# A change to a kernel

A Trainium2 kernel in Tile for eight cores. Each change is traced through the code before it is run; then its result is given, and at the end why.

## The inputs

From the reference program:

~~~python
kernel_name = 'mk_seq_postln_d1_jaxref_r4_b77ff8'
~~~

The reference program's inputs, by name, type and shape, before any split over the cores:

~~~text
L0_attn_x: bfloat16 [4, 1024, 256]
L0_attn_W_in: bfloat16 [256, 1160]
L0_attn_conv_w: bfloat16 [640, 4]
L0_attn_conv_b: bfloat16 [640]
L0_attn_dt_bias: bfloat16 [8]
L0_attn_A_log: bfloat16 [8]
L0_attn_D: bfloat16 [8]
L0_attn_norm_w: bfloat16 [512]
L0_attn_W_out: bfloat16 [512, 256]
L0_ffn_sg: bfloat16 [704, 256]
L0_ffn_su: bfloat16 [704, 256]
L0_ffn_sd: bfloat16 [256, 704]
L0_ffn_rg: bfloat16 [7, 704, 256]
L0_ffn_ru: bfloat16 [7, 704, 256]
L0_ffn_rd: bfloat16 [7, 256, 704]
L0_ffn_wr: bfloat16 [7, 256]
L0_ffn_rb: bfloat16 [7]
~~~

## The kernel

This version passes the check below. Parts that the changes do not touch are left out, as marked.

~~~python
import contextlib
import concourse.bass as bass
import concourse.tile as tile
from concourse import mybir
from concourse.dve_ops import TENSOR_MUL_SAT
from concourse.replica_groups import PhysicalAddress, get_dma_mask_from_physical, logical_to_physical_core_id
F32 = mybir.dt.float32
BF = mybir.dt.bfloat16
I32 = mybir.dt.int32
U32 = mybir.dt.uint32
ACT = mybir.ActivationFunctionType
ALU = mybir.AluOpType
GROUPS = [list(range(8))]
def input_shard_spec():
    return {}
def kernel(tc, ins, outs):
    nc = tc.nc
    V, S, G, T, SP = nc.vector, nc.scalar, nc.gpsimd, nc.tensor, nc.sync
    out = outs[0]
    x_d = ins["L0_attn_x"][:, :, :].flatten_outer_dims()
    with tc.sbuf_pool(name="glob", bufs=1) as gp, tc.psum_pool(name="ps", bufs=1) as pp, contextlib.ExitStack() as stack:
        mstack = contextlib.ExitStack()
        cp = mstack.enter_context(tc.sbuf_pool(name="const", bufs=1))
        bp = mstack.enter_context(tc.sbuf_pool(name="big", bufs=1))
        wp = mstack.enter_context(tc.sbuf_pool(name="work", bufs=2))
        def mm_ps(shape=(128, 512), dt=F32, name="mm"):
            return pp.tile(list(shape), dt, name=name, tag="mm", bufs=4)
        def tp_ps(shape=(128, 512), dt=BF, name="tp"):
            return pp.tile(list(shape), dt, name=name, tag="tp", bufs=2)
        def d_ps(shape=(128, 1024), dt=F32, name="dps"):
            return pp.tile(list(shape), dt, name=name, tag="d", bufs=1)
        mhalf = gp.tile([128, 1], F32, name="mhalf")
        def rsq(dst, src):
            t = wp.tile([128, 1], F32, name="rsqt")
            G.tensor_scalar(out=t[:], in0=src, scalar1=1e-5, scalar2=None, op0=ALU.add)
            G.tensor_tensor(out=dst[:], in0=t[:], in1=mhalf[:], op=ALU.pow)
        ET = mybir.EngineType
        stack.enter_context(contextlib.nullcontext())
        ordered = contextlib.ExitStack()
        ordered.enter_context(tc.manual_schedule(engines={ET.PE, ET.Activation, ET.DVE, ET.Pool}))
        idb = gp.tile([128, 128], BF, name="idb")
        G.memset(idb[:], 1.0)
        G.affine_select(out=idb[:], in_=idb[:], pattern=[[-1, 128]], base=0, channel_multiplier=1, compare_op=ALU.is_equal, fill=0.0)
        cbr = cp.tile([128, 640], BF, name="cbr")
        V.memset(cbr[:], 0.0)
        S.preload_act_table_set("natural_log_exp_and_others")
        pid_sp = SP.partition_id()
        cw = cp.tile([128, 5, 4], BF, name="cw")
        S.dma_start(out=cw[:], in_=ins["L0_attn_conv_w"][:, :].rearrange("(t p) k -> p t k", p=128))
        W = bp.tile([128, 2, 1160], BF, name="W")
        Win = ins["L0_attn_W_in"][:, :].rearrange("(k p) n -> p k n", p=128)
        S.dma_start(out=W[:, :, 512:1160], in_=Win[:, :, 512:1160])
        dtb8 = cp.tile([128, 8], BF, name="dtb8")
        S.dma_start(out=dtb8[:], in_=ins["L0_attn_dt_bias"][:].partition_broadcast(128))
        xt = bp.tile([128, 4, 256], BF, name="xt")
        SP.dma_start(out=xt[:], in_=x_d[bass.ds(pid_sp * 512, 512), :].rearrange("(c p) d -> p c d", p=128))
        hal = cp.tile([3, 256], BF, name="hal")
        hb = (pid_sp // 2) * 1024 + (pid_sp % 2) * 509
        SP.dma_start(out=hal[:], in_=x_d[bass.ds(hb, 3), :])
        pidi = cp.tile([128, 1], U32, name="pidi")
        SP.dma_start(out=pidi[:], in_=nc.partition_id_tensor[:, :].partition_broadcast(128))
        alog = cp.tile([128, 8], BF, name="alog")
        SP.dma_start(out=alog[:], in_=ins["L0_attn_A_log"][:].partition_broadcast(128))
        SP.dma_start(out=cbr[0:1, :], in_=ins["L0_attn_conv_b"][:].unsqueeze(0))
        D8 = cp.tile([128, 8], BF, name="D8")
        SP.dma_start(out=D8[:], in_=ins["L0_attn_D"][:].partition_broadcast(128))
        egu = [gp.tile([128, 8, 1408], BF, name=f"egu{k}") for k in range(2)]
        edn = gp.tile([128, 8, 1536], BF, name="edn")
        hall = gp.tile([128, 8, 256], BF, name="hall")
        SP.dma_start(out=W[:, :, 0:512], in_=Win[:, :, 0:512])
        nas = [bp.tile([128, 2, 1536], BF, name=f"na{i}") for i in range(3)]
# ... lines 72 to 74 left out
        shared = [ins[k] for k in ("L0_ffn_sg", "L0_ffn_su", "L0_ffn_sd")]
        def own_load(i, a, dst, part):
            if i == 2:
                SP.dma_start(out=dst.rearrange("p (k i) -> p k i", k=2)[:, :, 0:704], in_=a.rearrange("(k p) i -> p k i", p=128))
            elif part == 0:
                SP.dma_start(out=dst.rearrange("p (t h) -> p t h", t=6)[:, 0:5, :], in_=a[0:640, :].rearrange("(t p) h -> p t h", p=128))
            else:
                SP.dma_start(out=dst.rearrange("p (t h) -> p t h", t=6)[0:64, 5, :], in_=a[640:704, :])
        order = [(0, 0), (1, 0), (0, 1), (1, 1), (2, 0)]
        for i, part in order:
            own_load(i, shared[i], nas[i][:, 0, :], part)
        for i, part in order:
            own_load(i, routed[i], nas[i][:, bass.ds(d7, 1), :].squeeze(1), part)
        ga, ua = (nas[i][:, 0, :].rearrange("p (t h) -> p t h", t=6) for i in range(2))
        da = nas[2][:, 0, :].rearrange("p (k i) -> p k i", k=2)
        Wo = bp.tile([128, 4, 256], BF, name="Wo")
        SP.dma_start(out=Wo[:], in_=ins["L0_attn_W_out"][:, :].rearrange("(k p) n -> p k n", p=128))
        nw = cp.tile([128, 4], BF, name="nw")
        SP.dma_start(out=nw[:], in_=ins["L0_attn_norm_w"][:].rearrange("(k p) -> p k", p=128))
        V.memset(mhalf[:], -0.5)
        onesb = gp.tile([128, 128], BF, name="onesb")
        V.memset(onesb[:], 1.0)
        rb8 = gp.tile([128, 8], BF, name="rb8")
        V.memset(rb8[:], -1e30)
        SP.dma_start(out=rb8[:, 0:7], in_=ins["L0_ffn_rb"][:].partition_broadcast(128))
        wr = gp.tile([128, 256], BF, name="wr")
        V.memset(wr[:], 0.0)
        SP.dma_start(out=wr[0:7, :], in_=ins["L0_ffn_wr"][:, :])
        pio = cp.tile([128, 1], I32, name="pio")
        G.iota(pio[:], pattern=[[0, 1]], base=0, channel_multiplier=1)
        iof = gp.tile([128, 8], F32, name="iof")
        G.iota(iof[:], pattern=[[1, 8]], base=0, channel_multiplier=0, allow_small_or_imprecise_dtypes=True)
        hio3 = cp.tile([128, 8, 128], BF, name="hio")
        hio = hio3[:]
        G.iota(hio, pattern=[[1, 8], [0, 128]], base=0, channel_multiplier=0, allow_small_or_imprecise_dtypes=True)
        mgu = [gp.tile([128, 11, 128], BF, name=f"mgu{k}") for k in range(2)]
        mdn = gp.tile([128, 6, 256], BF, name="mdn")
        G.memset(mdn[64:128, 5, :], 0.0)
        idf = cp.tile([128, 128], F32, name="idf")
        G.tensor_copy(out=idf[:], in_=idb[:])
        e127 = cp.tile([128, 128], F32, name="e127")
        G.memset(e127[:], 1.0)
        G.affine_select(out=e127[:], in_=e127[:], pattern=[[0, 128]], base=-127, channel_multiplier=1, compare_op=ALU.is_equal, fill=0.0)
        maskt = cp.tile([128, 4, 128], BF, name="maskt")
        G.memset(maskt[:], 0.0)
        G.affine_select(out=maskt[:], in_=maskt[:], pattern=[[0, 4], [1, 128]], base=0, channel_multiplier=-1, compare_op=ALU.is_ge, fill=-1e38)
        pb = cp.tile([128, 7], I32, name="pb")
        sh_and = dict(op0=ALU.arith_shift_right, op1=ALU.bitwise_and)
        V.tensor_scalar(out=pb[:, 0:1], in0=pio[:], scalar1=7, scalar2=None, op0=ALU.bitwise_and)
        V.tensor_scalar(out=pb[:, 1:2], in0=pio[:], scalar1=3, scalar2=3, **sh_and)
        V.tensor_scalar(out=pb[:, 2:3], in0=pio[:], scalar1=5, scalar2=None, op0=ALU.arith_shift_right)
        V.tensor_scalar(out=pb[:, 3:4], in0=pio[:], scalar1=3, scalar2=None, op0=ALU.bitwise_and)
        V.tensor_scalar(out=pb[:, 4:5], in0=pio[:], scalar1=3, scalar2=1, **sh_and)
        V.tensor_scalar(out=pb[:, 5:6], in0=pio[:], scalar1=4, scalar2=1, **sh_and)
        V.tensor_scalar(out=pb[:, 6:7], in0=pio[:], scalar1=2, scalar2=1, **sh_and)
        pf = cp.tile([128, 7], F32, name="pf")
        V.tensor_copy(out=pf[:], in_=pb[:])
        mO, m23 = pf[:, 4:5], pf[:, 5:6]
        pinv = cp.tile([128, 2], F32, name="pinv")
        V.tensor_scalar(out=pinv[:], in0=pf[:, 4:6], scalar1=-1.0, scalar2=1.0, op0=ALU.mult, op1=ALU.add)
        mE, m01 = pinv[:, 0:1], pinv[:, 1:2]
        qs = cp.tile([128, 2], F32, name="qs")
        V.scalar_tensor_tensor(out=qs[:, 0:1], in0=pf[:, 2:3], scalar=2.0, in1=pf[:, 6:7], op0=ALU.mult, op1=ALU.add)
        V.scalar_tensor_tensor(out=qs[:, 1:2], in0=pf[:, 1:2], scalar=-100.0, in1=qs[:, 0:1], op0=ALU.mult, op1=ALU.add)
        m4 = cp.tile([128, 4], F32, name="m4")
        chm = cp.tile([128, 4], F32, name="chm")
        chA = cp.tile([128, 4], F32, name="chA")
        chB = cp.tile([128, 4], F32, name="chB")
        V.tensor_scalar(out=m4[:], in0=iof[:, 0:4], scalar1=pf[:, 3:4], scalar2=None, op0=ALU.is_equal)
        V.tensor_scalar(out=chm[:], in0=iof[:, 0:4], scalar1=pf[:, 2:3], scalar2=None, op0=ALU.is_equal)
        V.tensor_scalar(out=chA[:], in0=chm[:], scalar1=m23, scalar2=-1.0, op0=ALU.mult, op1=ALU.mult)
        V.tensor_scalar(out=chB[:], in0=chm[:], scalar1=m01, scalar2=None, op0=ALU.mult)
        d8 = cp.tile([128, 8], F32, name="d8")
        V.tensor_scalar(out=d8[:], in0=iof[:], scalar1=pf[:, 0:1], scalar2=None, op0=ALU.is_equal)
        xT = bp.tile([128, 2, 516], BF, name="xT")
# ... lines 150 to 152 left out
        cwf = cp.tile([128, 5, 4], F32, name="cwf")
        V.tensor_copy(out=cwf[:], in_=cw[:])
        dg = bp.tile([128, 5, 4, 128], BF, name="dg")
        def diag(ts, eng):
            for t in ts:
                for k in range(4):
                    if eng is S:
                        S.activation(out=dg[:, t, k, :], in_=idb[:], func=ACT.Copy, scale=cwf[:, t, k:k + 1])
                    else:
                        eng.tensor_scalar(out=dg[:, t, k, :], in0=idb[:], scalar1=cwf[:, t, k:k + 1], scalar2=None, op0=ALU.mult)
# ... lines 163 to 165 left out
        Wdt = cp.tile([128, 2, 4, 8], BF, name="Wdt")
        for kt in range(2):
            V.tensor_copy(out=Wdt[:, kt], in_=W[:, kt, 1152:1160].unsqueeze(1).to_broadcast([128, 4, 8]))
        for kt in range(2):
# ... lines 170 to 177 left out
        t8 = cp.tile([128, 8], F32, name="t8")
        dtb = cp.tile([128, 1], F32, name="dtb")
        V.tensor_tensor(out=t8[:], in0=d8[:], in1=dtb8[:], op=ALU.mult)
        V.reduce_sum(out=dtb[:], in_=t8[:], axis=mybir.AxisListType.X)
        pidh = cp.tile([128, 1], I32, name="pidh")
        half = cp.tile([128, 1], F32, name="half")
        hm = cp.tile([3, 256], BF, name="hm")
        ph = tp_ps(shape=(128, 2, 4), name="htp")
        V.tensor_scalar(out=pidh[:], in0=pidi[:].bitcast(I32), scalar1=1, scalar2=None, op0=ALU.bitwise_and)
        V.tensor_copy(out=half[:], in_=pidh[:])
        V.tensor_scalar(out=hm[:], in0=hal[:], scalar1=half[0:3, :], scalar2=None, op0=ALU.mult)
        def ct(name, dt=F32):
            return cp.tile([128, 128], dt, name=name)
        Xc = bp.tile([128, 5, 516], BF, name="Xc")
        def inproj_ch(t):
            px = mm_ps(name="pxc")
            for kt in range(2):
                T.matmul(px[:], lhsT=W[:, kt, 512 + 128 * t:640 + 128 * t], rhs=xT[:, kt, 3:515], start=(kt == 0), stop=(kt == 1))
            if t not in (2, 3):
                S.activation(out=Xc[:, t, 3:515], in_=px[:], func=ACT.Copy)
            return px
        av = ct("av")
        S.activation(out=av[:], in_=pdt[:], func=ACT.Abs, bias=dtb[:])
        vp = ct("vp")
        V.tensor_scalar(out=vp[:], in0=pdt[:], scalar1=dtb[:], scalar2=0.0, op0=ALU.add, op1=ALU.max)
        ee = ct("ee")
        S.activation(out=ee[:], in_=av[:], func=ACT.Exp, scale=-1.0)
        lnw = ct("lnw")
        S.activation(out=lnw[:], in_=ee[:], func=ACT.Ln, bias=1.0)
        t8b = cp.tile([128, 8], F32, name="t8b")
        alg = cp.tile([128, 1], F32, name="alg")
        V.tensor_tensor(out=t8b[:], in0=d8[:], in1=alog[:], op=ALU.mult)
        V.reduce_sum(out=alg[:], in_=t8b[:], axis=mybir.AxisListType.X)
        eA = cp.tile([128, 1], F32, name="eA")
        S.activation(out=eA[:], in_=alg[:], func=ACT.Exp)
        inproj_ch(4)
        inproj_ch(0)
        for kt in range(2):
            T.transpose(ph[:, kt, 0:3], hm[:, kt * 128:(kt + 1) * 128], idb[0:3, 0:3])
        V.tensor_copy(out=xT[:, :, 0:3], in_=ph[:, :, 0:3])
# ... lines 218 to 224 left out
        ue = ct("ue")
        V.tensor_scalar(out=ue[:], in0=ee[:], scalar1=-0.5, scalar2=1.0, op0=ALU.mult, op1=ALU.add)
        V.tensor_mul(out=ue[:], in0=ue[:], in1=ee[:])
        V.tensor_max(out=ue[:], in0=ue[:], in1=lnw[:])
        dt = ct("dt")
        V.tensor_add(out=dt[:], in0=ue[:], in1=vp[:])
        cum = ct("cum")
        V.tensor_tensor_scan(out=cum[:], data0=dt[:], data1=vp[:], initial=0.0, op0=ALU.add, op1=ALU.max)
        negA = cp.tile([128, 1], F32, name="negA")
        V.tensor_scalar(out=negA[:], in0=eA[:], scalar1=-1.0, scalar2=None, op0=ALU.mult)
        cend = cp.tile([128, 1], F32, name="cend")
        V.tensor_scalar(out=cend[:], in0=cum[:, 127:128], scalar1=negA[:], scalar2=None, op0=ALU.mult)
        ec = ct("ec")
        S.activation(out=ec[:], in_=cum[:], func=ACT.Exp, scale=negA[:])
        dec = ct("dec")
        S.activation(out=dec[:], in_=cum[:], func=ACT.Exp, scale=eA[:], bias=cend[:])
        S.preload_act_table_set("silu_and_others")
        V.tensor_copy(out=Xc[:, :, 0:3], in_=phx[:, :, 0:3])
        V.tensor_copy(out=Xc[:, 2, 3:515], in_=pxc2[:])
        V.tensor_copy(out=Xc[:, 3, 3:515], in_=pxc3[:])
        rm = cp.tile([128, 4], F32, name="rm")
        V.tensor_scalar(out=rm[:], in0=iof[:, 0:4], scalar1=pf[:, 1:2], scalar2=None, op0=ALU.is_equal)
        t4 = ct("t4")
        V.tensor_scalar(out=t4[:], in0=dt[:], scalar1=rm[:, 1:2], scalar2=None, op0=ALU.mult)
        V.scalar_tensor_tensor(out=t4[:], in0=ec[:], scalar=rm[:, 0:1], in1=t4[:], op0=ALU.mult, op1=ALU.add)
        V.tensor_mul(out=dec[:], in0=dec[:], in1=dt[:])
        V.scalar_tensor_tensor(out=t4[:], in0=dec[:], scalar=rm[:, 2:3], in1=t4[:], op0=ALU.mult, op1=ALU.add)
        tm = cp.tile([128, 4, 4, 8], F32, name="tm")
        cd = cp.tile([128, 4, 4], F32, name="cd")
        cpd = cp.tile([128, 4, 4], F32, name="cpd")
        def wtrans(dst, blocks, eng):
            ps = mm_ps(shape=(128, 1024), dt=BF, name="wtp")
            off = 0
            np_ = 128
            for (a, n) in blocks:
                kk, mp = a.shape[0], a.shape[1]
                np_ = min(np_, mp)
                T.transpose(ps[0:mp, off:off + n], a, idb[0:kk, 0:kk])
                off += n
            if eng is S:
                S.activation(out=dst, in_=ps[0:np_, 0:off], func=ACT.Copy)
            else:
                V.tensor_copy(out=dst, in_=ps[0:np_, 0:off])
        def wtrans_gu(kt, e0, e1):
            hs = slice(kt * 128, kt * 128 + 128)
            wtrans(mgu[kt][:, 0:8, :].rearrange("p a b -> p (a b)"), [(w[:, j, hs], 128) for j in range(4) for w in (ga, ua)], e0)
            wtrans(mgu[kt][:, 8:11, :].rearrange("p a b -> p (a b)"), [(w[:, 4, hs], 128) for w in (ga, ua)] + [(w[0:64, 5, hs], 64) for w in (ga, ua)], e1)
        def wtrans_dn():
            wtrans(mdn[:, 0:4, :].rearrange("p a b -> p (a b)"), [(da[:, k, i * 128:(i + 1) * 128], 128) for i in range(4) for k in (0, 1)], V)
            wtrans(mdn[:, 4, :], [(da[:, k, 512:640], 128) for k in (0, 1)], V)
            wtrans(mdn[0:64, 5, :], [(da[:, k, 640:704], 128) for k in (0, 1)], V)
        zs = bp.tile([128, 4, 512], BF, name="zs")
        xs = bp.tile([128, 4, 512], BF, name="xs")
        pc4 = bp.tile([128, 4, 4, 128], BF, name="pc4")
        bcs, cT, gsb, bT = pc4[:, 0], pc4[:, 1], pc4[:, 2], pc4[0:64, 3]
        xdt = bp.tile([128, 4, 512], BF, name="xdt")
        xw = bp.tile([128, 4, 512], BF, name="xw")
        hl = bp.tile([128, 4, 256], F32, name="hl")
        hbuf = bp.tile([128, 256], BF, name="hbuf")
        cTs = bp.tile([128, 4, 4, 128], BF, name="cTs")
        Mt = bp.tile([128, 4, 8, 128], BF, name="Mt")
        Ms = [Mt[:, c] for c in range(4)]
        def conv(c, mid=None):
            pbc = tp_ps(shape=(128, 128), dt=F32, name="pbc")
            T.matmul(pbc[:], lhsT=onesb[:], rhs=cbr[:, 512:640], start=True, stop=False)
            for k in range(4):
                T.matmul(pbc[:], lhsT=Xc[:, 4, 128 * c + k:128 * c + k + 128], rhs=dg[:, 4, k, :], start=False, stop=(k == 3))
            px = mm_ps(name="px")
            T.matmul(px[:], lhsT=onesb[:], rhs=cbr[:, 0:512], start=True, stop=False, skip_group_check=True)
            for t in range(4):
                if t == 2 and mid:
                    mid()
                for k in range(4):
                    T.matmul(px[:, 128 * t:128 * t + 128], lhsT=Xc[:, t, 128 * c + k:128 * c + k + 128], rhs=dg[:, t, k, :], start=False, stop=(k == 3), skip_group_check=True)
            S.activation(out=bcs[:, c, :], in_=pbc[:], func=ACT.Silu)
            S.activation(out=xs[:, c, :], in_=px[:], func=ACT.Silu)
        def zproj(c):
            pz = mm_ps(name="pz")
            for kt in range(2):
                T.matmul(pz[:], lhsT=xT[:, kt, 3 + 128 * c:131 + 128 * c], rhs=W[:, kt, 0:512], start=(kt == 0), stop=(kt == 1))
            S.activation(out=zs[:, c, :], in_=pz[:], func=ACT.Silu)
        def decay(c):
            halves = [d_ps()] if c % 2 == 0 else [mm_ps(name="dm0"), mm_ps(name="dm1")]
            for hh in range(2):
                o = halves[0][:, hh * 512:hh * 512 + 512] if c % 2 == 0 else halves[hh][:]
                T.matmul(o, lhsT=lhc[:, c, :], rhs=rhD[:, 4 * hh:4 * hh + 4, :].rearrange("p a b -> p (a b)"), start=True, stop=False)
                T.matmul(o, lhsT=idb[:], rhs=maskt[:].rearrange("p a b -> p (a b)"), start=False, stop=True)
            for i, t in enumerate(halves):
                w = 1024 // len(halves)
                S.activation(out=Ms[c].rearrange("p h t -> p (h t)")[:, i * w:(i + 1) * w], in_=t[:], func=ACT.Exp)
        def mulM(c):
            V.tensor_tensor(out=Ms[c], in0=Ms[c], in1=gsb[:, c, :].unsqueeze(1).to_broadcast([128, 8, 128]), op=ALU.mult)
        def post1(c):
            pb_ = tp_ps(shape=(128, 128), name="bctp")
            T.transpose(pb_[:], bcs[:, c, :], idb[:])
            V.tensor_copy(out=bT[:, c, :], in_=pb_[0:64, :])
            V.tensor_copy(out=cT[0:64, c, :], in_=pb_[64:128, :])
            V.tensor_copy(out=cT[64:128, c, :], in_=pb_[64:128, :])
        def state(c):
            pst = mm_ps(shape=(128, 256), name="pst")
            T.matmul(pst[0:64, :], lhsT=bcs[:, c, 0:64], rhs=xw[:, c, 0:256], start=True, stop=True)
            T.matmul(pst[64:128, :], lhsT=bcs[:, c, 0:64], rhs=xw[:, c, 256:512], start=True, stop=True)
            if c == 0:
                V.tensor_copy(out=hl[:, 1, :], in_=pst[:])
            else:
                hv = wp.tile([128, 256], F32, name="hv")
                V.tensor_tensor(out=hv[:].rearrange("p (h d) -> p h d", h=4), in0=hl[:, c, :].rearrange("p (h d) -> p h d", h=4), in1=cd[:, c, :].unsqueeze(2).to_broadcast([128, 4, 64]), op=ALU.mult)
                V.tensor_tensor(out=(hl[:, c + 1, :] if c < 3 else hbuf[:]), in0=hv[:], in1=pst[:], op=ALU.add)
        def scores(c):
            pg = tp_ps(shape=(128, 128), dt=F32, name="pg")
            T.matmul(pg[:], lhsT=bT[:, c, :], rhs=cT[0:64, c, :], start=True, stop=True)
            V.tensor_copy(out=gsb[:, c, :], in_=pg[:])
        def scaled_c(c):
            pe_ = mm_ps(name="pec")
            T.matmul(pe_[:], lhsT=selE[:, 2 * c:2 * c + 2, :].rearrange("p a b -> p (a b)"), rhs=ecd[:].rearrange("p a b -> p (a b)"), start=True, stop=True)
            V.tensor_tensor(out=cTs[:, c], in0=pe_[:].rearrange("p (h t) -> p h t", h=4), in1=cT[:, c, :].unsqueeze(1).to_broadcast([128, 4, 128]), op=ALU.mult)
        def xwt(c):
            G.tensor_tensor(out=xw[:, c, :].rearrange("p (h d) -> p h d", h=8), in0=xs[:, c, :].rearrange("p (h d) -> p h d", h=8), in1=tm[:, c, 2, :].unsqueeze(2).to_broadcast([128, 8, 64]), op=ALU.mult)
        hcs = xT[:].rearrange("p k n -> p (k n)")[:, 0:1024].rearrange("p (c n) -> p c n", c=4)
        def hstart(c):
            if c == 0:
                V.tensor_scalar(out=hcs[:, 0, :], in0=hall[:, bass.ds((pid_v // 2) * 2, 1), :].squeeze(1), scalar1=half[:], scalar2=None, op0=ALU.mult)
                return
            hv2 = wp.tile([128, 256], F32, name="hv")
            eng = V if c == 1 else G
            eng.tensor_tensor(out=hv2[:].rearrange("p (h d) -> p h d", h=4), in0=hcs[:, 0, :].rearrange("p (h d) -> p h d", h=4), in1=cpd[:, c, :].unsqueeze(2).to_broadcast([128, 4, 64]), op=ALU.mult)
            eng.tensor_tensor(out=hcs[:, c, :], in0=hv2[:], in1=hl[:, c, :], op=ALU.add)
        def wt1():
            wtrans_gu(1, S, S)
            return cc.remote_dma_broadcast_einops(egu[1][:], mgu[1][:].rearrange("p a b -> p (a b)"), remote_sem=cc.sems[1], **bc)
        def wt2():
            return cc.remote_dma_broadcast_einops(edn[:], mdn[:].rearrange("p a b -> p (a b)"), remote_sem=cc.sems[2], **bc)
        ecd = cp.tile([128, 4, 128], BF, name="ecd")
        selE = cp.tile([128, 8, 64], BF, name="selE")
        delta = cp.tile([128, 8, 128], BF, name="delta")
        rhD = delta
        lhc = cp.tile([128, 4, 128], BF, name="lhc")
        hi, lo, pc, vr = (ct(n, BF) for n in ("hi", "lo", "pc", "vr"))
        dd_ = cp.tile([128, 8, 128], BF, name="ddiag")
        nwf = cp.tile([128, 4], F32, name="nwf")
        Wos = Wo
        G.tensor_scalar(out=delta[:], in0=hio, scalar1=pf[:, 0:1], scalar2=None, op0=ALU.is_equal)
        G.tensor_tensor(out=dd_[:], in0=idb[:].unsqueeze(1).to_broadcast([128, 8, 128]), in1=D8[:].unsqueeze(2).to_broadcast([128, 8, 128]), op=ALU.mult)
# ... lines 368 to 370 left out
        def xdtt(c):
            G.tensor_tensor(out=xdt[:, c, :].rearrange("p (h d) -> p h d", h=8), in0=xs[:, c, :].rearrange("p (h d) -> p h d", h=8), in1=tm[:, c, 1, :].unsqueeze(2).to_broadcast([128, 8, 64]), op=ALU.mult)
        def tmT():
            ptm = mm_ps(shape=(128, 128), name="ptm")
            T.transpose(ptm[:], t4[:], idf[:])
            V.tensor_copy(out=tm[:].rearrange("p c r h -> p (c r h)"), in_=ptm[:])
# ... lines 377 to 379 left out
        V.tensor_scalar(out=hi[:], in0=cum[:], scalar1=negA[:], scalar2=None, op0=ALU.mult)
        V.scalar_tensor_tensor(out=lo[:], in0=cum[:], scalar=negA[:], in1=hi[:], op0=ALU.mult, op1=ALU.subtract)
        V.tensor_scalar(out=pc[:], in0=hi[:], scalar1=mE, scalar2=None, op0=ALU.mult)
        V.scalar_tensor_tensor(out=pc[:], in0=lo[:], scalar=mO, in1=pc[:], op0=ALU.mult, op1=ALU.add)
        V.tensor_scalar(out=vr[:], in0=pc[:], scalar1=m01, scalar2=m23, op0=ALU.mult, op1=ALU.add)
        V.tensor_tensor(out=rhD[:], in0=delta[:], in1=vr[:].unsqueeze(1).to_broadcast([128, 8, 128]), op=ALU.mult)
# ... lines 386 to 392 left out
        V.tensor_copy(out=cd[0:64], in_=pcd3[0:64, :, 0:4])
        V.tensor_copy(out=cd[64:128], in_=pcd3[64:128, :, 4:8])
        for c in range(4):
            V.tensor_scalar(out=lhc[:, c, :], in0=pc[:], scalar1=chA[:, c:c + 1], scalar2=chB[:, c:c + 1], op0=ALU.mult, op1=ALU.add)
        pid_v = V.partition_id()
        V.tensor_copy(out=cpd[:, 1, :], in_=cd[:, 0, :])
        V.tensor_mul(out=cpd[:, 2, :], in0=cpd[:, 1, :], in1=cd[:, 1, :])
        V.tensor_mul(out=cpd[:, 3, :], in0=cpd[:, 2, :], in1=cd[:, 2, :])
        V.tensor_scalar(out=selE[:], in0=hio[:, :, 0:64], scalar1=qs[:, 1:2], scalar2=None, op0=ALU.is_equal)
        xwt(2)
        conv(3)
# ... lines 404 to 413 left out
        zproj(3)
        S.preload_act_table_set("natural_log_exp_and_others")
        state(3)
        n2 = cc.remote_dma_broadcast_einops(hall[:], hbuf[:], remote_sem=cc.sems[3], **bc)
# ... lines 418 to 423 left out
        G.tensor_tensor(out=Wos[:], in0=Wo[:], in1=nw[:].unsqueeze(2).to_broadcast([128, 4, 256]), op=ALU.mult)
# ... lines 425 to 430 left out
        mulM(0)
        post1(2)
        post1(3)
        decay(2)
        scores(2)
        scaled_c(2)
        decay(3)
        mulM(1)
        hstart(0)
        scores(3)
        scaled_c(3)
        n4 = wt1()
        S.preload_act_table_set("silu_and_others")
        x1f = gp.tile([128, 4, 256], F32, name="x1f")
        x1b = gp.tile([128, 4, 256], BF, name="x1b")
        x1l = W[:].rearrange("p k n -> p (k n)")[:, 1024:2048].rearrange("p (c n) -> p c n", c=4)
        x1T = gp.tile([128, 2, 512], BF, name="x1T")
        x1lT = W[:].rearrange("p k n -> p (k n)")[:, 0:1024].rearrange("p (k n) -> p k n", k=2)
        yzs = [None] * 4
        pys = [None] * 4
        rss = [None] * 4
        yTs = [None] * 4
        def y_a(c):
            pt = None
            if c % 2 == 1:
                pt = d_ps(shape=(128, 2, 512), name="py")
                ptv = [pt[:, hh, 0:256] for hh in range(2)]
            else:
                ptv = [mm_ps(shape=(128, 256), name=f"pyh{hh}")[:] for hh in range(2)]
            for hh in range(2):
                for n, (l, r) in enumerate(((dd_, xs), (Ms[c], xdt))):
                    for h4 in range(4):
                        h = 4 * hh + h4
                        T.matmul(ptv[hh][:, h4 * 64:h4 * 64 + 64], lhsT=l[:, h, :], rhs=r[:, c, h * 64:h * 64 + 64], start=(n == 0 and h4 == 0), stop=False, skip_group_check=True)
            for h4 in range(4):
                for hh in range(2):
                    T.matmul(ptv[hh][:, h4 * 64:h4 * 64 + 64], lhsT=cTs[64 * hh:64 * hh + 64, c, h4, :], rhs=hcs[64 * hh:64 * hh + 64, c, h4 * 64:h4 * 64 + 64], start=False, stop=True, skip_group_check=True)
            pys[c] = (pt, ptv)
        def y_z(c):
            pt, ptv = pys[c]
            yz = yzs[c] = wp.tile([128, 512], BF, name="yz")
            if c % 2 == 1:
                V.tensor_tensor(out=yz[:].rearrange("p (a b) -> p a b", a=2), in0=pt[:, :, 0:256], in1=zs[:, c, :].rearrange("p (a b) -> p a b", a=2), op=ALU.mult)
            else:
                for hh in range(2):
                    V.tensor_tensor(out=yz[:, hh * 256:hh * 256 + 256], in0=ptv[hh], in1=zs[:, c, hh * 256:hh * 256 + 256], op=ALU.mult)
        def y_b(c):
            yz = yzs[c]
            ss = wp.tile([128, 1], F32, name="ss")
            sq = wp.tile([128, 512], BF, name="sq", bufs=1)
            pyt = tp_ps(shape=(128, 4, 128), name="pyt")
            for k in range(4):
                T.transpose(pyt[:, k, :], yz[:, k * 128:(k + 1) * 128], idb[:])
            yT = yTs[c] = wp.tile([128, 4, 128], BF, name="yT")
            S.activation(out=yT[:], in_=pyt[:], func=ACT.Copy)
            S.activation(out=sq[:], in_=yz[:], func=ACT.Square, scale=512.0 ** -0.5, accum_out=ss[:])
            rss[c] = wp.tile([128, 1], F32, name="rs")
            rsq(rss[c], ss[:])
        def y_c(c):
            po = mm_ps(shape=(128, 256), name="po")
            for k in range(4):
                T.matmul(po[:], lhsT=yTs[c][:, k, :], rhs=Wos[:, k, :], start=(k == 0), stop=(k == 3))
            r1 = wp.tile([128, 256], F32, name="r1")
            V.scalar_tensor_tensor(out=r1[:], in0=po[:], scalar=rss[c][:], in1=xt[:, c, :], op0=ALU.mult, op1=ALU.add)
            bs = wp.tile([128, 6], F32, name="bs")
            V.bn_stats(out=bs[:], in_=r1[:])
            mv = wp.tile([128, 2], F32, name="mv")
            V.bn_aggr(out=mv[:], in_=bs[:])
            rstd = wp.tile([128, 1], F32, name="rstd")
            rsq(rstd, mv[:, 1:2])
            return r1, mv, rstd
        def y_d(c, r1, mv, rstd):
            V.tensor_scalar(out=x1f[:, c, :], in0=r1[:], scalar1=mv[:, 0:1], scalar2=rstd[:], op0=ALU.subtract, op1=ALU.mult)
            eng = G if c < 3 else V
            if c < 3:
                S.activation(out=x1b[:, c, :], in_=x1f[:, c, :], func=ACT.Copy)
            else:
                V.tensor_copy(out=x1b[:, c, :], in_=x1f[:, c, :])
            eng.tensor_tensor(out=x1l[:, c, :], in0=x1f[:, c, :], in1=x1b[:, c, :], op=ALU.subtract)
        def y_e(c):
            ps = tp_ps(shape=(128, 4, 128), name="x1tp")
            for n, src in enumerate((x1b, x1l)):
                for kt in range(2):
                    T.transpose(ps[:, 2 * n + kt, :], src[:, c, kt * 128:(kt + 1) * 128], idb[:])
            for n, dst in enumerate((x1T, x1lT)):
                if c < 3:
                    S.activation(out=dst[:, :, c * 128:(c + 1) * 128], in_=ps[:, 2 * n:2 * n + 2, :], func=ACT.Copy)
                else:
                    V.tensor_copy(out=dst[:, :, c * 128:(c + 1) * 128], in_=ps[:, 2 * n:2 * n + 2, :])
        wrT = gp.tile([128, 2, 8], BF, name="wrT")
        def wr_t():
            ps = tp_ps(shape=(128, 2, 128), name="wrtp")
            for kt in range(2):
                T.transpose(ps[:, kt, :], wr[:, kt * 128:(kt + 1) * 128], idb[:])
            V.tensor_copy(out=wrT[:], in_=ps[:, :, 0:8])
        lg = gp.tile([128, 4, 8], F32, name="lg")
        mx = gp.tile([128, 4, 8], F32, name="mx")
        mi = gp.tile([128, 4, 8], U32, name="mi")
        def top2(c):
            pl = tp_ps(shape=(128, 8), dt=F32, name="pl")
            for n, src in enumerate((x1T, x1lT)):
                for kt in range(2):
                    T.matmul(pl[:], lhsT=src[:, kt, c * 128:(c + 1) * 128], rhs=wrT[:, kt, :], start=(n == 0 and kt == 0), stop=(n == 1 and kt == 1))
            V.tensor_tensor(out=lg[:, c, :], in0=pl[:], in1=rb8[:], op=ALU.add)
            V.max(out=mx[:, c, :], in_=lg[:, c, :])
            V.max_index(out=mi[:, c, :], in_max=mx[:, c, :], in_values=lg[:, c, :])
        def fill(n):
            wf = mm_ps(name="fill")
            for _ in range(n):
                T.matmul(wf[:].rearrange("p (a b) -> p a b", a=4), lhsT=idb[:], rhs=idb[:].unsqueeze(1).to_broadcast([128, 4, 128]), start=True, stop=True)
        hstart(1)
        hstart(2)
# ... lines 543 to 546 left out
        y_a(1)
        y_z(1)
        y_b(0)
        y_a(2)
        mulM(3)
        y_z(2)
        y_b(1)
        ln0 = y_c(0)
        y_a(3)
        y_z(3)
        y_b(2)
        ln1 = y_c(1)
        y_d(0, *ln0)
        y_b(3)
        ln2 = y_c(2)
        wtrans_dn()
        y_d(1, *ln1)
        wr_t()
        y_e(0)
        ln3 = y_c(3)
        y_d(2, *ln2)
        n1 = wt2()
        fill(3)
        y_e(1)
        fill(2)
        y_d(3, *ln3)
        top2(0)
        y_e(2)
        fill(2)
        top2(1)
        top2(2)
        y_e(3)
        fill(2)
        top2(3)
        tri = gp.tile([128, 128], BF, name="tri")
        G.memset(tri[:], 1.0)
        G.affine_select(out=tri[:], in_=tri[:], pattern=[[1, 128]], base=0, channel_multiplier=-1, compare_op=ALU.is_gt, fill=0.0)
        z8 = gp.tile([128, 8], F32, name="z8")
        G.memset(z8[:], 0.0)
        io16 = gp.tile([128, 1024], mybir.dt.float16, name="io16")
        G.iota(io16[:], pattern=[[1, 1024]], base=0, channel_multiplier=0, allow_small_or_imprecise_dtypes=True)
        mstack.close()
        ep = stack.enter_context(tc.sbuf_pool(name="moe", bufs=1))
        wp = stack.enter_context(tc.sbuf_pool(name="work2", bufs=2))
        cc.wait_inc(cc.sems[0], n0, acquire=[egu[0][:]])
        cc.wait_inc(cc.sems[1], n4, acquire=[egu[1][:]])
        hTe = [ep.tile([128, 6, 512], BF, name=f"hTe{i}") for i in range(2)]
        for i in range(2):
            G.memset(hTe[i][64:128, 5, :], 0.0)
        ys = [[ep.tile([128, 512], BF, name=f"ys{i}{kt}") for kt in range(2)] for i in range(2)]
# ... lines 597 to 599 left out
        oall = ep.tile([128, 8, 1024], BF, name="oall")
# ... lines 601 to 608 left out
        hT = ep.tile([128, 6, 512], BF, name="hT")
        wg = gu[7]
        Xe = ep.tile([128, 7, 2, 512], BF, name="Xe")
        Pes = {}
        def shared_gu(j):
# ... lines 614 to 616 left out
            sg = wp.tile([128, 512], BF, name="sgs")
            if j < 5:
                put = mm_ps(name="put")
                for kt in range(2):
                    T.matmul(put[:], lhsT=wg[kt][:, 2 * j + 1, :], rhs=x1T[:, kt, :], start=(kt == 0), stop=(kt == 1))
                S.activation(out=sg[:], in_=pgt[:], func=ACT.Silu)
                return lambda: V.tensor_tensor(out=hT[:, j, :], in0=sg[:], in1=put[:], op=ALU.mult)
            S.activation(out=sg[0:64, :], in_=pgt[0:64, :], func=ACT.Silu)
            return lambda: V.tensor_tensor(out=hT[0:64, 5, :], in0=sg[0:64, :], in1=pgt[64:128, :], op=ALU.mult)
        def counts(e):
            eng_ = V
            r = nc.values_load(cI[0:1, e:e + 1], engines=[ET.PE, ET.Activation, ET.DVE] + ([ET.Pool] if eng_ is G else []), min_val=1, max_val=512, skip_runtime_bounds_check_because="a token count of 512 rows, floored at one")
            for eng in (T, S, V) + ((G,) if eng_ is G else ()):
                eng.move_shape([eng.shape_register(e)], [[(1, r)]])
            Pe = Pes[e] = wp.tile([128, 4, 512], BF, name="Pe", bufs=3)
            rv = eng_.shape_register(e)
            for c in range(4):
                eng_.tensor_scalar(out=Pe[:, c, :].shape_from_register(rv), in0=io16[:, 0:512].shape_from_register(rv), scalar1=rke[:, c, e:e + 1], scalar2=None, op0=ALU.is_equal)
        def gather(e, kts=(0, 1)):
            Pe, rt, rs_ = Pes[e], T.shape_register(e), S.shape_register(e)
            for kt in kts:
                px = tp_ps(dt=F32, name="px")
                for c in range(4):
                    T.matmul(px[:].shape_from_register(rt), lhsT=x1b[:, c, kt * 128:(kt + 1) * 128], rhs=Pe[:, c, :].shape_from_register(rt), start=(c == 0), stop=(c == 3))
                S.activation(out=Xe[:, e, kt, :].shape_from_register(rs_), in_=px[:].shape_from_register(rs_), func=ACT.Copy)
        B48 = [128, 4, 8]
        mif = ep.tile([128, 4, 2], F32, name="mif")
        V.tensor_copy(out=mif[:], in_=mi[:, :, 0:2])
        ohs = []
        for k in range(2):
            oh = ep.tile([128, 4, 8], F32, name=f"oh{k}")
            V.tensor_tensor(out=oh[:], in0=iof[:].unsqueeze(1).to_broadcast(B48), in1=mif[:, :, k:k + 1].to_broadcast(B48), op=ALU.is_equal)
            ohs.append(oh)
        mb = ep.tile([128, 4, 8], BF, name="mb")
        V.tensor_tensor(out=mb[:], in0=ohs[0][:], in1=ohs[1][:], op=ALU.add)
# ... lines 652 to 657 left out
        rk = ep.tile([128, 5, 8], F32, name="rk")
        V.tensor_copy(out=rk[:], in_=pr[:])
        cI = ep.tile([1, 8], I32, name="cI")
        cO = ep.tile([1, 8], I32, name="cO")
        V.tensor_scalar(out=cI[:], in0=rk[0:1, 4, :], scalar1=1.0, scalar2=None, op0=ALU.max)
        rke = ep.tile([128, 4, 8], F32, name="rke")
        V.scalar_tensor_tensor(out=rke[:], in0=rk[:, 0:4, :], scalar=1.0, in1=mb[:], op0=ALU.add, op1=ALU.mult)
        V.tensor_scalar(out=rke[:], in0=rke[:], scalar1=-1.0, scalar2=None, op0=ALU.add)
# ... lines 666 to 669 left out
        incl = ep.tile([128, 8], F32, name="incl")
        V.tensor_tensor_scan(out=incl[:], data0=rk[:, 4, :], data1=z8[:], initial=0.0, op0=ALU.add, op1=ALU.add)
        offs = ep.tile([128, 8], F32, name="offs")
        V.tensor_tensor(out=offs[:], in0=incl[:], in1=rk[:, 4, :], op=ALU.subtract)
        V.tensor_copy(out=cO[:], in_=offs[0:1, :])
# ... lines 675 to 680 left out
        st = ep.tile([128, 4, 8], F32, name="st")
        th = ep.tile([128, 4], F32, name="th")
        sk = [ep.tile([128, 4, 8], F32, name=f"sk{k}") for k in range(2)]
        slot = [ep.tile([128, 4], F32, name=f"slot{k}") for k in range(2)]
        wk2 = [ep.tile([128, 4], F32, name=f"wk{k}") for k in range(2)]
        Pk = [ep.tile([128, 4, 1024], BF, name=f"P{k}") for k in range(2)]
        PT = ep.tile([128, 8, 512], BF, name="PT")
        def slots():
            V.tensor_tensor(out=st[:], in0=rk[:, 0:4, :], in1=offs[:].unsqueeze(1).to_broadcast(B48), op=ALU.add)
            V.tensor_tensor(out=th[:].unsqueeze(2), in0=mx[:, :, 0:1], in1=mx[:, :, 1:2], op=ALU.subtract)
            S.activation(out=th[:], in_=th[:], func=ACT.Tanh, scale=0.5)
            for k in range(2):
                V.tensor_tensor(out=sk[k][:], in0=st[:], in1=ohs[k][:], op=ALU.mult)
                V.reduce_sum(out=slot[k][:], in_=sk[k][:], axis=mybir.AxisListType.X)
                V.tensor_scalar(out=wk2[k][:], in0=th[:], scalar1=(0.5, -0.5)[k], scalar2=0.5, op0=ALU.mult, op1=ALU.add)
        def onehots(c):
            for k in range(2):
                V.tensor_scalar(out=Pk[k][:, c, :], in0=io16[:], scalar1=slot[k][:, c:c + 1], scalar2=wk2[k][:, c:c + 1], op0=ALU.is_equal, op1=ALU.mult)
            G.tensor_tensor(out=Pk[0][:, c, :], in0=Pk[0][:, c, :], in1=Pk[1][:, c, :], op=ALU.add)
        def combine(c):
            ps = tp_ps(shape=(128, 8, 128), name="ptp")
            for sl in range(8):
                T.transpose(ps[:, sl, :], Pk[0][:, c, sl * 128:sl * 128 + 128], idb[:])
            if c % 2:
                S.activation(out=PT[:, :, c * 128:(c + 1) * 128], in_=ps[:], func=ACT.Copy)
            else:
                V.tensor_copy(out=PT[:, :, c * 128:(c + 1) * 128], in_=ps[:])
        SW = 1536
        YT = [ep.tile([128, SW], BF, name=f"YT{kt}") for kt in range(2)]
        oreg = {}
        def pair(i):
            if i % 3 == 0:
                t = d_ps(name="bgu")
                return t[:, 0:512], t[:, 512:1024]
            return mm_ps(name="bg")[:], mm_ps(name="bu")[:]
        def gate_up(e, j):
            rt, rs_, rv = T.shape_register(e), S.shape_register(e), V.shape_register(e)
            h = hTe[e % 2]
            bg, bu = pair(e * 6 + j)
            for kt in range(2):
                T.matmul(bg.shape_from_register(rt), lhsT=gu[e][kt][:, 2 * j, :], rhs=Xe[:, e, kt, :].shape_from_register(rt), start=(kt == 0), stop=(kt == 1))
            if j < 5:
                for kt in range(2):
                    T.matmul(bu.shape_from_register(rt), lhsT=gu[e][kt][:, 2 * j + 1, :], rhs=Xe[:, e, kt, :].shape_from_register(rt), start=(kt == 0), stop=(kt == 1))
                up, rows = bu, slice(0, 128)
            else:
                up, rows = bg[64:128, :], slice(0, 64)
            sg = wp.tile([128, 512], BF, name="sgd", bufs=3)
            S.activation(out=sg[rows, :].shape_from_register(rs_), in_=bg[rows, :].shape_from_register(rs_), func=ACT.Silu)
            V.custom_op(TENSOR_MUL_SAT, out=h[rows, j, :].shape_from_register(rv), in0=sg[rows, :].shape_from_register(rv), in1=up.shape_from_register(rv), s0=3.0e38, s1=-3.0e38)
        def down(e, kt, eng):
            rt = T.shape_register(e)
            h = hTe[e % 2]
            if kt == 0:
                oreg[e] = nc.values_load(cO[0:1, e:e + 1], engines=[ET.DVE if e > 4 else ET.Pool], min_val=0, max_val=1024, skip_runtime_bounds_check_because="a running sum of 1024 slots")
            yd = tp_ps(dt=F32, name="yd")
            for j in range(6):
                T.matmul(yd[:].shape_from_register(rt), lhsT=dn[e][:, j, kt * 128:(kt + 1) * 128], rhs=h[:, j, :].shape_from_register(rt), start=(j == 0), stop=(j == 5))
            if e == 6:
                return yd
            copy_y(e, kt, eng, yd)
        def place_y(e, kt):
            (V if e > 4 else G).tensor_copy(out=YT[kt][:, bass.ds(oreg[e], 512)], in_=ys[e % 2][kt][:])
        def copy_y(e, kt, eng, yd, place=True):
            rs_, rv = S.shape_register(e), V.shape_register(e)
            yt = ys[e % 2][kt]
            if eng is S:
                S.activation(out=yt[:].shape_from_register(rs_), in_=yd[:].shape_from_register(rs_), func=ACT.Copy)
            else:
                V.tensor_copy(out=yt[:].shape_from_register(rv), in_=yd[:].shape_from_register(rv))
            if place:
                place_y(e, kt)
        Ys = ep.tile([128, 8, 256], BF, name="Ys")
        accs = [None] * 4
        def shared_down(c):
            accs[c] = mm_ps(shape=(128, 256), name="acc")
            for j in range(6):
                kk = 128 if j < 5 else 64
                T.matmul(accs[c][:], lhsT=hT[0:kk, j, c * 128:(c + 1) * 128], rhs=dn[7][0:kk, j, :], start=(j == 0), stop=False)
        def part(c, half):
            for sl in range(4 * half, 4 * half + 4):
                T.matmul(accs[c][:], lhsT=PT[:, sl, c * 128:(c + 1) * 128], rhs=Ys[:, sl, :], start=False, stop=(sl == 7))
        def unslot(half, engs, later=False):
            ps = d_ps(shape=(128, 2, 2, 2, 256), dt=BF, name="ytp")
            for q in range(2):
                for s2 in range(2):
                    for kt in range(2):
                        sl = 4 * half + 2 * q + s2
                        T.transpose(ps[:, q, 0, s2, kt * 128:kt * 128 + 128], YT[kt][:, sl * 128:sl * 128 + 128], idb[:])
            def copies():
                for q, eng in enumerate(engs):
                    o = Ys[:, 4 * half + 2 * q:4 * half + 2 * q + 2, :]
                    if eng is S:
                        S.activation(out=o, in_=ps[:, q, 0], func=ACT.Copy)
                    else:
                        V.tensor_copy(out=o, in_=ps[:, q, 0])
            if later:
                return copies
            copies()
        slots()
        for e in range(7):
            for j in range(6):
                gate_up(e, j)
                if j == 0 and e < 5:
                    gather(e + 2, (0,))
                if j == 1 and e > 0:
                    down(e - 1, 0, S)
                if j == 2 and e < 5:
                    gather(e + 2, (1,))
                if j == 3 and e > 0:
                    down(e - 1, 1, S)
                if j == 3 and e < 4:
                    counts(e + 3)
                if j == 4 and e < 3:
                    shared_gu(e + 3)()
                if j == 2 and e < 4:
                    onehots(e)
                if j == 5 and e >= 2 and e < 6:
                    combine(e - 2)
        shared_down(0)
        ucopy = unslot(0, (S, S), True)
        yd0 = down(6, 0, S)
        yd1 = down(6, 1, V)
        copy_y(6, 0, S, yd0, False)
        copy_y(6, 1, V, yd1, False)
        ucopy()
        place_y(6, 0)
        place_y(6, 1)
        shared_down(1)
        unslot(1, (V, S))
        part(0, 0)
        def to_rank0(slots_, src, sem, dst):
            for arm in tc.SwitchCoreId([ET.Pool, ET.SP], n=128):
                rank = arm.logical % 8
                phys = [logical_to_physical_core_id(arm.logical - rank + r) for r in range(8)]
                masks = [get_dma_mask_from_physical(p, phys[0]) for p in phys]
                if rank:
                    pa = PhysicalAddress.from_phys(phys[0])
                    cc.remote_dma(slots_[:, rank, :], src, remote_sem=sem, pid=pa.pnc, routing_id=pa.rid, dma_engine_mask=masks[rank])
                else:
                    cc.wait_inc(sem, sum(bin(m).count("1") for m in masks[1:]), acquire=[slots_])
                    SP.dma_start(out=dst, in_=slots_)
        ov = oall[:].rearrange("p r f -> p (r f)").rearrange("p (c r d) -> p c r d", c=4, r=8)
        def scatter(c):
# ... lines 825 to 830 left out
            r2 = wp.tile([128, 256], F32, name="r2")
            V.tensor_tensor(out=r2[:], in0=acc[:], in1=x1f[:, c, :], op=ALU.add)
            bs = wp.tile([128, 6], F32, name="bs")
            V.bn_stats(out=bs[:], in_=r2[:])
            mv = wp.tile([128, 2], F32, name="mv")
            V.bn_aggr(out=mv[:], in_=bs[:])
            rstd = wp.tile([128, 1], F32, name="rstd")
            rsq(rstd, mv[:, 1:2])
            return r2, mv, rstd
        def finish(c, r2, mv, rstd):
            V.tensor_scalar(out=ov[:, c, 0], in0=r2[:], scalar1=mv[:, 0:1], scalar2=rstd[:], op0=ALU.subtract, op1=ALU.mult)
            dst = out[:, :, :].flatten_outer_dims().rearrange("(r c p) d -> c p r d", r=8, p=128)[c]
            to_rank0(ov[:, c], ov[:, c, 0], so_[c], dst)
        ln = scatter(0)
        for c in range(1, 4):
# ... lines 846 to 851 left out
~~~

## The check

Each version is built for the chip and then run in the instruction-level simulator with its race detector on. The run must end, and the outputs must be finite and agree with the reference within bounds. A version can fail by a data race, a semaphore race, a deadlock, NaN or inf, wrong values, a read of memory that it has not written, or a refusal by the build. The simulator fills memory that was never written with NaN and refuses most reads of bytes that still belong to an earlier tile. Tile gives a tile its slot at its first write; tiles of one tag take their slots in the order in which the code first writes them, while other ready work may be reordered; a deadlock over slots is found when the kernel is built.

## Change 1, to the kernel above

~~~diff
--- before.py
+++ after.py
@@ -29,11 +29,11 @@
             return pp.tile(list(shape), dt, name=name, tag="tp", bufs=2)
         def d_ps(shape=(128, 1024), dt=F32, name="dps"):
             return pp.tile(list(shape), dt, name=name, tag="d", bufs=1)
-        mhalf = gp.tile([128, 1], F32, name="mhalf")
-        def rsq(dst, src):
+        epst = gp.tile([128, 1], F32, name="epst")
+        def rsq(dst, src, scale=1.0):
             t = wp.tile([128, 1], F32, name="rsqt")
-            G.tensor_scalar(out=t[:], in0=src, scalar1=1e-5, scalar2=None, op0=ALU.add)
-            G.tensor_tensor(out=dst[:], in0=t[:], in1=mhalf[:], op=ALU.pow)
+            S.activation(out=t[:], in_=src, func=ACT.Ln, bias=epst[:], scale=scale)
+            S.activation(out=dst[:], in_=t[:], func=ACT.Exp, scale=-0.5)
         ET = mybir.EngineType
         stack.enter_context(contextlib.nullcontext())
         ordered = contextlib.ExitStack()
@@ -91,7 +91,7 @@
         SP.dma_start(out=Wo[:], in_=ins["L0_attn_W_out"][:, :].rearrange("(k p) n -> p k n", p=128))
         nw = cp.tile([128, 4], BF, name="nw")
         SP.dma_start(out=nw[:], in_=ins["L0_attn_norm_w"][:].rearrange("(k p) -> p k", p=128))
-        V.memset(mhalf[:], -0.5)
+        V.memset(epst[:], 1e-5)
         onesb = gp.tile([128, 128], BF, name="onesb")
         V.memset(onesb[:], 1.0)
         rb8 = gp.tile([128, 8], BF, name="rb8")
@@ -270,9 +270,9 @@
             wtrans(mgu[kt][:, 0:8, :].rearrange("p a b -> p (a b)"), [(w[:, j, hs], 128) for j in range(4) for w in (ga, ua)], e0)
             wtrans(mgu[kt][:, 8:11, :].rearrange("p a b -> p (a b)"), [(w[:, 4, hs], 128) for w in (ga, ua)] + [(w[0:64, 5, hs], 64) for w in (ga, ua)], e1)
         def wtrans_dn():
-            wtrans(mdn[:, 0:4, :].rearrange("p a b -> p (a b)"), [(da[:, k, i * 128:(i + 1) * 128], 128) for i in range(4) for k in (0, 1)], V)
-            wtrans(mdn[:, 4, :], [(da[:, k, 512:640], 128) for k in (0, 1)], V)
-            wtrans(mdn[0:64, 5, :], [(da[:, k, 640:704], 128) for k in (0, 1)], V)
+            wtrans(mdn[:, 0:4, :].rearrange("p a b -> p (a b)"), [(da[:, k, i * 128:(i + 1) * 128], 128) for i in range(4) for k in (0, 1)], S)
+            wtrans(mdn[:, 4, :], [(da[:, k, 512:640], 128) for k in (0, 1)], S)
+            wtrans(mdn[0:64, 5, :], [(da[:, k, 640:704], 128) for k in (0, 1)], S)
         zs = bp.tile([128, 4, 512], BF, name="zs")
         xs = bp.tile([128, 4, 512], BF, name="xs")
         pc4 = bp.tile([128, 4, 4, 128], BF, name="pc4")
@@ -440,7 +440,6 @@
         scores(3)
         scaled_c(3)
         n4 = wt1()
-        S.preload_act_table_set("silu_and_others")
         x1f = gp.tile([128, 4, 256], F32, name="x1f")
         x1b = gp.tile([128, 4, 256], BF, name="x1b")
         x1l = W[:].rearrange("p k n -> p (k n)")[:, 1024:2048].rearrange("p (c n) -> p c n", c=4)
@@ -482,10 +481,10 @@
             for k in range(4):
                 T.transpose(pyt[:, k, :], yz[:, k * 128:(k + 1) * 128], idb[:])
             yT = yTs[c] = wp.tile([128, 4, 128], BF, name="yT")
+            S.activation(out=sq[:], in_=yz[:], func=ACT.Square, accum_out=ss[:])
             S.activation(out=yT[:], in_=pyt[:], func=ACT.Copy)
-            S.activation(out=sq[:], in_=yz[:], func=ACT.Square, scale=512.0 ** -0.5, accum_out=ss[:])
             rss[c] = wp.tile([128, 1], F32, name="rs")
-            rsq(rss[c], ss[:])
+            rsq(rss[c], ss[:], 1.0 / 512)
         def y_c(c):
             po = mm_ps(shape=(128, 256), name="po")
             for k in range(4):
@@ -502,10 +501,7 @@
         def y_d(c, r1, mv, rstd):
             V.tensor_scalar(out=x1f[:, c, :], in0=r1[:], scalar1=mv[:, 0:1], scalar2=rstd[:], op0=ALU.subtract, op1=ALU.mult)
             eng = G if c < 3 else V
-            if c < 3:
-                S.activation(out=x1b[:, c, :], in_=x1f[:, c, :], func=ACT.Copy)
-            else:
-                V.tensor_copy(out=x1b[:, c, :], in_=x1f[:, c, :])
+            eng.tensor_copy(out=x1b[:, c, :], in_=x1f[:, c, :])
             eng.tensor_tensor(out=x1l[:, c, :], in0=x1f[:, c, :], in1=x1b[:, c, :], op=ALU.subtract)
         def y_e(c):
             ps = tp_ps(shape=(128, 4, 128), name="x1tp")
@@ -556,26 +552,26 @@
         y_z(3)
         y_b(2)
         ln1 = y_c(1)
-        y_d(0, *ln0)
         y_b(3)
         ln2 = y_c(2)
-        wtrans_dn()
+        y_d(0, *ln0)
+        ln3 = y_c(3)
+        S.preload_act_table_set("silu_and_others")
         y_d(1, *ln1)
         wr_t()
-        y_e(0)
-        ln3 = y_c(3)
+        wtrans_dn()
         y_d(2, *ln2)
         n1 = wt2()
-        fill(3)
+        y_e(0)
+        y_d(3, *ln3)
         y_e(1)
         fill(2)
-        y_d(3, *ln3)
         top2(0)
         y_e(2)
+        top2(1)
         fill(2)
-        top2(1)
+        y_e(3)
         top2(2)
-        y_e(3)
         fill(2)
         top2(3)
         tri = gp.tile([128, 128], BF, name="tri")
@@ -761,23 +757,22 @@
             for sl in range(4 * half, 4 * half + 4):
                 T.matmul(accs[c][:], lhsT=PT[:, sl, c * 128:(c + 1) * 128], rhs=Ys[:, sl, :], start=False, stop=(sl == 7))
         def unslot(half, engs, later=False):
-            ps = d_ps(shape=(128, 2, 2, 2, 256), dt=BF, name="ytp")
+            pss = [d_ps(shape=(128, 2, 256), dt=BF, name="ytp"), tp_ps(shape=(128, 2, 256), dt=BF, name="ytp2")]
             for q in range(2):
                 for s2 in range(2):
                     for kt in range(2):
                         sl = 4 * half + 2 * q + s2
-                        T.transpose(ps[:, q, 0, s2, kt * 128:kt * 128 + 128], YT[kt][:, sl * 128:sl * 128 + 128], idb[:])
+                        T.transpose(pss[q][:, s2, kt * 128:kt * 128 + 128], YT[kt][:, sl * 128:sl * 128 + 128], idb[:])
             def copies():
                 for q, eng in enumerate(engs):
                     o = Ys[:, 4 * half + 2 * q:4 * half + 2 * q + 2, :]
                     if eng is S:
-                        S.activation(out=o, in_=ps[:, q, 0], func=ACT.Copy)
+                        S.activation(out=o, in_=pss[q][:], func=ACT.Copy)
                     else:
-                        V.tensor_copy(out=o, in_=ps[:, q, 0])
+                        V.tensor_copy(out=o, in_=pss[q][:])
             if later:
                 return copies
             copies()
-        slots()
         for e in range(7):
             for j in range(6):
                 gate_up(e, j)
@@ -798,14 +793,15 @@
                 if j == 5 and e >= 2 and e < 6:
                     combine(e - 2)
         shared_down(0)
-        ucopy = unslot(0, (S, S), True)
+        ucopy = unslot(0, (V, V), True)
         yd0 = down(6, 0, S)
         yd1 = down(6, 1, V)
         copy_y(6, 0, S, yd0, False)
         copy_y(6, 1, V, yd1, False)
-        ucopy()
+        S.preload_act_table_set("natural_log_exp_and_others")
         place_y(6, 0)
         place_y(6, 1)
+        ucopy()
         shared_down(1)
         unslot(1, (V, S))
         part(0, 0)
~~~

### Trace

1. Hunks in order.
 - `mhalf` becomes `epst`. `rsq` moves from two Pool instructions to two ScalarE instructions (Ln, Exp) and gains `scale`.
 - `V.memset(epst[:], 1e-5)` replaces the -0.5 memset.
 - `wtrans_dn` evacuates its three "mm" PSUM tiles on S instead of V.
 - The silu preload after `wt1()` goes.
 - `y_b`: Square comes before Copy, without its scale; the 1/512 moves into `rsq`.
 - `y_d`: the x1b copy moves to Pool for c<3 and stays on V for c=3.
 - Tail order of `y_c`, `y_d`, `y_e`, `wr_t`, `wtrans_dn`, `top2`, `fill`, with a silu preload after `y_c(3)`. This touches the work-pool tags r1, bs, mv, rstd, rsqt, rs and yT, plus PSUM tags tp and mm.
 - `unslot`: one d tile becomes one d tile plus one tp tile.
 - The call `slots()` before the expert loop is deleted.
 - `ucopy` runs on V and after `place_y`; a natural_log preload is added.

2. `rsq` operands. `S.activation(out=t[:], in_=src, func=ACT.Ln, bias=epst[:], scale=scale)` takes a [128,1] pointer bias, which ScalarE allows. Who writes `epst`? `V.memset(epst[:], 1e-5)`, long before the first `y_b`. It lives in `gp`, which survives `mstack.close()`.

3. Arithmetic. The old path accumulates (yz·512^-0.5)², adds 1e-5 and raises to -0.5. The new one takes Ln(ss/512 + 1e-5), then Exp(-0.5·t): the same quantity. For `mv[:, 1:2]` the scale is 1.0. The Trainium skill gives exp errors of at most a few hundred ULP in the measured ranges, small beside bf16. Values agree.

4. Tables. Ln and Exp share natural_log_exp_and_others, preloaded before `state(3)`. With the silu preload after `wt1()` gone, that set serves through `y_c(3)`. The Trainium skill says the compiler back end inserts a load before any activation that needs one, so misplaced preloads would cost time only.

5. `wtrans_dn` on S. `wtrans` has a branch `if eng is S` reading `ps[0:np_, 0:off]` by Copy. ScalarE may read bf16 PSUM. The last block has a of 128 by 64, so np_ = 64 and the output `mdn[0:64, 5, :]` matches. `n1 = wt2()` still follows.

6. `y_d` for c<3: Pool copies x1f to x1b and then subtracts. Both are SBUF tiles, legal for Pool. x1b is consumed only by the next Pool instruction, `y_e` and `gather`; Tile supplies semaphores for these.

7. Tail order against work slots. `wp` is `tc.sbuf_pool(name="work", bufs=2)`, and `r1 = wp.tile([128, 256], F32, name="r1")` has no bufs of its own: two slots. `r1` is last read by `y_d` on V: `in0=r1[:], scalar1=mv[:, 0:1], scalar2=rstd[:]`.
 Before the change: `y_c(0)`, `y_c(1)`, `y_d(0)`, `y_c(2)`, `y_d(1)`, `y_c(3)`, `y_d(2)`. At each new `r1` only one older one is still held.
 After: `y_c(0)` takes slot 0, `y_c(1)` takes slot 1, then `y_b(3)`, then `y_c(2)` wants a third `r1`. Its first write is `V.scalar_tensor_tensor(out=r1[:], in0=po[:], ...)`. Slot 0 is free only after `y_d(0, *ln0)`, which now comes after `ln2 = y_c(2)`.

8. Could the scheduler run `y_d(0)` first? It is ready by data: its r1, mv and rstd come from `y_c(0)`. But `ordered.enter_context(tc.manual_schedule(engines={ET.PE, ET.Activation, ET.DVE, ET.Pool}))` names DVE, and no printed line closes `ordered` before this place. The context's name and the hand-placed `fill` calls indicate written order on DVE. Then V's third r1 write waits for slot 0, and slot 0 waits for a V instruction behind it on the same queue. It is a cycle on a single engine. `mv` and `rstd` also have two slots and the same three holders. The pattern recurs at `y_c(3)`, where r1 of 1 and 2 are held and `y_d(1)` comes later.
 Four lines are left out after `hstart(2)`. The missing calls `hstart(3)`, `y_a(0)`, `mulM(2)` and `y_z(0)` would fill them; their content is not needed for the count of slots.

9. Other tags in the tail. yT: `y_b(3)` writes the fourth tile and needs the second, read by `y_c(1)`, which precedes it. `rs` is read in `y_c`, with the same count. tp tiles are each evacuated within their own helper. These are clear.

10. `unslot`. `pss[0]` takes tag d (1 slot), `pss[1]` takes tag tp (2 slots). In the delayed call: tp holds `ytp2`, then `yd0` takes the other slot, then `yd1` wants a third tp. `ytp2` is freed by `ucopy`, which on V now follows `copy_y(6, 1, V, ...)`. `yd0` is freed by `copy_y(6, 0, S, ...)`, written after `down(6, 1)`, but on S; `down(6, 1)` is PE work. Slots go round by release: `yd1` can take the slot of `yd0` once S has copied it, and nothing that S waits for there is written behind `yd1`. No cycle if any freed slot serves. If slots were taken strictly in rotation, `yd1` would need `ytp2`, whose V copy stands behind V's read of `yd1`; the Tile pool allocates from free slots, so this is not relied upon.

11. `slots()` deleted. Its body is the only printed writer of `slot[k]`, `wk2[k]` and `th`. `onehots(0)` at e=0, j=2 reads `scalar1=slot[k][:, c:c + 1], scalar2=wk2[k][:, c:c + 1]`. Between the definition and the loop no lines are left out, so nothing can call it before the read. This is a certain read of tiles with no writer, later in the program than the r1 cycle.

12. Weighing. Two faults stand. The unwritten `slot` and `wk2` hold on every schedule. The r1 cycle depends on DVE keeping written order, which the manual schedule indicates; it belongs to the build's slot allocation and sits earlier in the code, so it should be met first. The forecast is a slot deadlock at build, with the unwritten read as the main alternative.

Verdict before the run: it deadlocks (chance of passing: 2 in 100).

### Result

The version deadlocked.

~~~text
concourse.bass_interp.DeadlockException: Deadlock detected!
Tile r1_893 (needed by I-894, InstTensorScalarPtr from kernel.py::493) is waiting for a slot of tag 'r1' (without tag= or offset=, a tile's tag is its name) of pool 'work' (bufs=2); all of that tag's slots are held by r1_808, r1_864.
Tile wtp_943 (needed by I-944, InstMatmult from kernel.py::262) is waiting for a slot of tag 'mm' of pool 'ps' (bufs=4); all of that tag's slots are held by po_888, po_906, wtp_929, wtp_939.
If the tiles on a line above must be live at the same time, raise bufs= for their tag or give some of them another tag.
Core 0, ins I-896, InstBNStats from kernel.py::495 deadlocked waiting for instruction I-894, InstTensorScalarPtr from kernel.py::493 to complete in instruction I-896
Core 0, ins I-898, InstBNStatsAggregate from kernel.py::497 deadlocked waiting for instruction I-896, InstBNStats from kernel.py::495 to complete in instruction I-898
Core 0, ins I-901, InstActivation from kernel.py::35 deadlocked waiting for instruction I-898, InstBNStatsAggregate from kernel.py::497 to complete in instruction I-901
Core 0, ins I-902, InstActivation from kernel.py::36 deadlocked waiting for instruction I-901, InstActivation from kernel.py::35 to complete in instruction I-902
Core 0, ins I-903, InstTensorScalarPtr from kernel.py::502 deadlocked waiting for instruction I-898, InstBNStatsAggregate from kernel.py::497 to start in instruction I-903
Core 0, ins I-904, InstTensorCopy from kernel.py::504 deadlocked waiting for instruction I-903, InstTensorScalarPtr from kernel.py::502 to complete in instruction I-904
Core 0, ins I-905, InstTensorTensor from kernel.py::505 deadlocked waiting for instruction I-904, InstTensorCopy from kernel.py::504 to complete in instruction I-905
Core 0, ins I-905, InstTensorTensor from kernel.py::505 deadlocked waiting for instruction I-903, InstTensorScalarPtr from kernel.py::502 to complete in instruction I-905
[cut]
~~~

## Trying a fix

Steps 7 and 8 found it: r1_893 is the tile of `y_c(2)`, and r1_808 and r1_864 are those of `y_c(0)` and `y_c(1)`. The wtp_943 line follows from that block. Step 11's deleted `slots()` must return too; moving each `y_d` needs no space.

~~~diff
--- before.py
+++ after.py
@@ -554,9 +554,9 @@
         ln1 = y_c(1)
         y_b(3)
+        y_d(0, *ln0)
         ln2 = y_c(2)
-        y_d(0, *ln0)
+        y_d(1, *ln1)
         ln3 = y_c(3)
         S.preload_act_table_set("silu_and_others")
-        y_d(1, *ln1)
         wr_t()
         wtrans_dn()
@@ -774,4 +774,5 @@
                 return copies
             copies()
+        slots()
         for e in range(7):
             for j in range(6):
~~~

Each third `r1`, `mv` and `rstd` now comes after the `y_d` that reads the oldest, so two slots suffice, and every Ln and Exp of the tail still precedes the silu preload. `slots()` writes `slot` and `wk2` before `onehots(0)`. The main risk is the delayed `unslot`: `yd1` needs the slot of `yd0` while `ytp2` stays held, which ScalarE's copy should release. Left-out lines are a smaller risk, so a pass is likely. Chance of passing: 83 in 100.

The patched version passed the check.

The pass confirms the order: `y_d(0)` before `y_c(2)` and `y_d(1)` before `y_c(3)` fit two slots, and the delayed `unslot` closes no cycle. It cures the slot fault. The patch gives up that part of the change's order on V and keeps the Ln and Exp pairs before the silu preload. No run tested restoring `slots()` alone, and the patched version was not run on a chip.

## Why change 1 failed

A tag with two slots allows two tiles between a first write and a last read. Where the second tile's slot cannot come free first, and the third tile's first write and the oldest tile's last read share an engine kept in written order, the read must be written first. The count comes from the code, the block from the message. Before the change `y_d(0, *ln0)` stood ahead of `y_c(2)`, and `y_d(1, *ln1)` ahead of `y_c(3)`.

On a chip. The build stops while the instructions are being ordered, so no program exists and nothing reaches a chip.

The trace in hindsight. Steps 7 and 8 decided it and hold. Step 8 inferred written order on DVE from the name `manual_schedule`; the deadlock, and the pass after a reordering with no slot added, support that.

Step 9 passed over `mm`, which the message also lists. Its wait is a consequence: `po_888` is read by the blocked I-894, and the pass leaves that tag's four slots as they were.

The patched version keeps step 10's `unslot` unchanged, so its doubt is settled: no cycle there. Step 11's missing `slots()` is a second fault by the printed code, and the patched version restores the call. No run shows that the read would fail by itself.

To carry over. When calls under a manual schedule are reordered, count for each tag they use the tiles written before the first one's last reader in the new order, and compare with bufs. A count above bufs deadlocks where every release of a slot waits, directly or through other engines, for the new tile's first write. A slot that another engine can release first is enough, as ScalarE's copy of `yd0` is for `yd1`.
